# Separable image convolution with generated filters, then sampled channel whitening

A Trainium2 kernel in Tile, and a series of changes to it. Each change is traced through the code, then its result is given.

A small sine network on TensorE, ScalarE and VectorE generates two filter banks, which go to DRAM and come back as Toeplitz tiles in `toep`. Under `manual_schedule`, 32 steps of (channel group, image) run four items each: `group` multiplies the first factor of one item together with the second factor of the item two places earlier, then `store` writes the finished channels to `y_d` and queues `pack_ops`. Those ops, issued by `pack`, copy every ninth pixel into `samp[n]` by predicated copies, nine per batch, so that only the full set of nine writes every row. `covariance(n)` multiplies `samp[n]` with itself on TensorE, and `whitening` turns the accumulated `cov` into `W` and `shift` by Newton steps. `load_y` reloads 32 pieces of `y_d`, 13 of them before the last loop, into slots of the pools named in `homes`, and that loop applies `W` and `shift` in place and stores to `out`; tracked tile accesses and slot releases order the engines.

## The inputs

The reference program's inputs, by name, type and shape:

~~~text
x: float32 [4, 64, 256, 256]
L0_conv_z: float32 [1, 256, 33]
L0_conv_Xw1: float32 [33, 64]
L0_conv_Xb1: float32 [64]
L0_conv_Xw2: float32 [64, 64]
L0_conv_Xb2: float32 [64]
L0_conv_Xw3: float32 [64, 64]
L0_conv_Xb3: float32 [64]
L0_conv_Xwo: float32 [64, 64]
L0_conv_Xfreq: float32 [1, 64]
L0_conv_Yw1: float32 [33, 64]
L0_conv_Yb1: float32 [64]
L0_conv_Yw2: float32 [64, 64]
L0_conv_Yb2: float32 [64]
L0_conv_Yw3: float32 [64, 64]
L0_conv_Yb3: float32 [64]
L0_conv_Ywo: float32 [64, 64]
L0_conv_Yfreq: float32 [1, 64]
L0_conv_bias: float32 [64]
~~~

## The kernel

This version passes the check below.

~~~python
import math
from contextlib import ExitStack
import concourse.bass as bass
import concourse.tile as tile
from concourse import mybir
from concourse.masks import make_identity
from concourse._compat import with_exitstack
F32 = mybir.dt.float32
I32 = mybir.dt.int32
AF = mybir.ActivationFunctionType
ALU = mybir.AluOpType
AX = mybir.AxisListType
AFTER = mybir.DependencyInfo(mybir.DependencyClass.Sync, mybir.DependencyReason.DATA)
NB, C, L = 4, 64, 256
P, H2 = 128, 2
EMB, ORDER = 33, 64
PIX = L * L
CG = 8
HP = P // 2
STEP = 9
NJ = 29
NSAMP = (NB * PIX + STEP - 1) // STEP
EPS = 0.01
N_ITER = 5
GW = P + L
FP = 4096
TP1 = 6.28125
TP2 = 2.0 * math.pi - TP1
MAGIC = 12582912.0
@with_exitstack
def conv_whiten_kernel(ctx: ExitStack, tc: tile.TileContext, a: dict, out: bass.AP):
    nc = tc.nc
    x = a["x"]
    const = ctx.enter_context(tc.tile_pool(name="const", bufs=1))
    xpool = ctx.enter_context(tc.tile_pool(name="xpool", bufs=4))
    epool = ctx.enter_context(tc.tile_pool(name="epool", bufs=2))
    spool = ctx.enter_context(tc.tile_pool(name="spool", bufs=NB))
    tpool = ctx.enter_context(tc.tile_pool(name="tpool", bufs=3))
    o1pool = ctx.enter_context(tc.tile_pool(name="o1pool", bufs=4))
    dram = ctx.enter_context(tc.tile_pool(name="dram", bufs=1, space=bass.MemoryType.DRAM))
    psA = ctx.enter_context(tc.tile_pool(name="psA", bufs=8, space=bass.MemoryType.PSUM))
    y_d = [dram.tile([H2 * C, PIX // H2], F32, tag=f"y{n}", name=f"y_d{n}") for n in range(NB)]
    g_d = dram.tile([P, GW], F32, tag="g", name="g_d")
    g0_d = dram.tile([2, GW], F32, tag="g0", name="g0_d")
    scratch = epool.tile([P, 16, L], F32, tag="extra", name="scratch")
    zw = scratch[0:EMB, 13:15, :].rearrange("p a w -> p (a w)")[:, 0 : L + P]
    nc.sync.dma_start(out=zw, in_=a["zw"])
    cols = const.tile([P, 4], F32, tag="cols", name="cols")
    nc.scalar.dma_start(out=cols, in_=a["cols"])
    bf = const.tile([P, 3], F32, tag="bf", name="bf")
    nc.vector.memset(bf[:, 0:1], 0.0)
    nc.scalar.activation(bf[:, 1:2], bf[:, 0:1], AF.Sin)
    wbd = scratch[:, 0:2, :].rearrange("p a w -> p (a w)")[:, 0 : 3 * P]
    nc.sync.dma_start(out=wbd, in_=a["wbd"])
    decay = scratch[:, 15, :]
    mask = const.tile([P, NB, H2, STEP], I32, tag="mask", name="mask")
    bias = const.tile([P, C], F32, tag="bias", name="bias")
    def load_x(t, g, n, c):
        nc.sync.dma_start(
            out=t[:, c : c + 2],
            in_=x[n, g][:, c : c + 2],
        )
    steps = [(g, n) for g in range(C // CG - 2) for n in range(NB)]
    steps += [(g, n) for n in range(NB) for g in range(C // CG - 2, C // CG)]
    x_tiles = [xpool.tile([P, CG, H2, L], F32, tag="in", name=f"x{u}") for u in range(4)]
    for c in range(0, CG, 2):
        load_x(x_tiles[0], *steps[0], c)
        if c == 0:
            nc.sync.dma_start(out=decay, in_=a["decay"])
    nc.sync.dma_start(out=mask, in_=a["mask"])
    nc.sync.dma_start(out=bias, in_=a["bias"].partition_broadcast(P))
    ident = const.tile([P, P], F32, tag="ident", name="ident")
    make_identity(nc, ident)
    samp = []
    for n in range(NB):
        t = spool.tile([P, FP], F32, tag="samp", name=f"samp{n}")
        samp.append(
            t[:, 0 : H2 * NJ * (C + 1)].rearrange("p (b j c) -> p b j c", b=H2, j=NJ)
        )
        nc.gpsimd.memset(samp[n][:, :, :, C : C + 1], 1.0)
        nc.gpsimd.memset(samp[n][:, :, NJ - 1, 0:C], 0.0)
    rows = const.tile([P, STEP], F32, tag="rows", name="rows")
    nc.gpsimd.tensor_copy(rows, mask[:, NB - 1, 0, :])
    pick = const.tile([P, STEP, P], F32, tag="pick", name="pick")
    for s in range(STEP):
        nc.gpsimd.tensor_scalar(pick[:, s, :], ident, rows[:, s : s + 1], None, ALU.mult)
    taps = scratch[:, 11:13, :].rearrange("p a w -> p (a w)")[:, 0:GW]
    nc.gpsimd.memset(taps[:, L:GW], 0.0)
    freq = cols[:, 3:4]
    nc.vector.tensor_scalar(bf, cols[:, 0:3], freq, None, ALU.mult)
    idle = o1pool.tile([P, H2 * L], F32, tag="o1", name="idle")
    nc.vector.memset(idle, 0.0)
    def busy(times):
        p = psA.tile([P, P], F32, tag="psA", name="busy")
        for _ in range(times):
            nc.tensor.matmul(p, lhsT=idle[:, 0:P], rhs=idle[:, P : 2 * P], start=True, stop=True)
    hs, wt = [zw[:, u * P : (u + 1) * P] for u in range(2)], zw[:, L : L + P]
    for i in range(3):
        for u in range(2):
            pm = psA.tile([P, P], F32, tag="psA", name=f"pm{i}_{u}")
            nc.tensor.matmul(pm, lhsT=wt, rhs=hs[u], start=True, stop=True)
            half = slice(u * P, (u + 1) * P)
            arg, k, nxt = (scratch[:, 2 + 3 * i + v, half] for v in range(3))
            nc.scalar.activation(arg, pm, AF.Identity, bias=bf[:, i : i + 1], scale=freq)
            nc.vector.tensor_scalar(k, arg, 1.0 / (2.0 * math.pi), MAGIC, ALU.mult, ALU.add)
            nc.vector.tensor_scalar(k, k, MAGIC, None, ALU.subtract)
            for part in (TP1, TP2):
                nc.vector.scalar_tensor_tensor(arg, k, -part, arg, ALU.mult, ALU.add)
            nc.vector.tensor_scalar(arg, arg, 3.1415925, -3.1415925, ALU.min, ALU.max)
            nc.scalar.activation(nxt, arg, AF.Sin)
            hs[u] = nxt
        wt = wbd[:, i * P : (i + 1) * P]
        busy((5, 10, 9)[i])
    for u in range(2):
        half = slice(u * P, (u + 1) * P)
        pf = psA.tile([P, P], F32, tag="psA", name=f"pf{u}")
        nc.tensor.matmul(pf, lhsT=wt, rhs=hs[u], start=True, stop=True)
        nc.vector.tensor_tensor(taps[:, half], pf, decay[:, half], ALU.mult)
    nc.sync.dma_start(out=g0_d, in_=taps[0:2])
    nc.scalar.dma_start(out=g_d, in_=taps)
    busy(20)
    def new_toeplitz(g):
        return tpool.tile([P, 2, CG, L], F32, tag="toep", name=f"toep_{g}")
    def load_toeplitz(t, g, f, half, lo=0, hi=CG):
        source, row = (g0_d, 0) if (g, f, lo) == (0, 0, 0) else (g_d, f * C + g * CG + lo)
        skip = 0 if f == half else HP
        nc.sync.dma_start(
            out=t[half * HP : (half + 1) * HP, f, lo:hi, skip:],
            in_=bass.AP(
                tensor=source.tensor,
                offset=source.offset + row * GW + skip,
                ap=[[1, HP], [GW, hi - lo], [1, L - skip]],
            ),
        )
    def toeplitz_products(units, ks):
        fence = {}
        for k in ks:
            w = HP if k == L // HP - 1 else P
            for u, unit in enumerate(units):
                ends = []
                for m in range(H2):
                    for q in range(0, P, w):
                        for low in range(2):
                            ps, src, t = unit[(k + low) % 2]
                            parts = slice(low * HP, (low + 1) * HP)
                            stop = HP * k - 1 if k else None
                            mm = nc.tensor.matmul(
                                ps[q : q + w, m, HP * k : L],
                                lhsT=src[parts, k // 2, m * P + q : m * P + q + w],
                                rhs=t[parts, : stop : -1] if k else t[parts, ::-1],
                                start=(k == ks[0] and m == 0),
                                stop=(k == ks[-1] and m == H2 - 1),
                                skip_group_check=True,
                            )
                            if m == 0 and k != ks[0]:
                                tc.add_manual_dep(
                                    mm.ins, fence[u].ins.name, AFTER, reason="row tiles"
                                )
                            if m == H2 - 1:
                                ends.append(mm.ins.name)
                if k != ks[-1]:
                    fence[u] = nc.gpsimd.nop()
                    for name in ends:
                        tc.add_manual_dep(fence[u].ins, name, AFTER, reason="row tiles")
    def toeplitz_alone(jobs, which):
        fence = {}
        for step in range(L // HP):
            for m in range(H2):
                for u, (ps, src, t) in enumerate(jobs):
                    k = step ^ u
                    low = (k + which) % 2
                    parts = slice(low * HP, (low + 1) * HP)
                    stop = HP * k - 1 if k else None
                    mm = nc.tensor.matmul(
                        ps[m][:, HP * k : L],
                        lhsT=src[parts, k // 2, m * P : (m + 1) * P],
                        rhs=t[parts, : stop : -1] if k else t[parts, ::-1],
                        start=(step == 0),
                        stop=(step == L // HP - 1),
                        skip_group_check=True,
                    )
                    if step:
                        tc.add_manual_dep(mm.ins, fence[m, u].ins.name, AFTER, reason="row tiles")
                    if step < L // HP - 1:
                        fence[m, u] = nc.gpsimd.nop()
                        tc.add_manual_dep(fence[m, u].ins, mm.ins.name, AFTER, reason="row tiles")
    def half_group(item, which):
        g, n, c, xt, o1s = item
        jobs = []
        for u in range(2):
            banks = [
                psA.tile([P, L], F32, tag="psA", name=f"ph{which}_{g}_{n}_{c + u}_{m}")
                for m in range(H2)
            ]
            jobs.append((banks, (o1s[u] if which else xt[:, c + u]), toep[g][:, which, c + u, :]))
        toeplitz_alone(jobs, which)
        if which == 0:
            for u in range(2):
                o1s.append(o1pool.tile([P, H2, L], F32, tag="o1", name=f"o1_{g}_{n}_{c + u}"))
        for m in range(H2):
            for u in range(2):
                ps = jobs[u][0][m]
                if which == 0:
                    copy = nc.vector.tensor_copy if u else nc.scalar.copy
                    for to, fr in ((slice(0, HP), slice(HP, P)), (slice(HP, P), slice(0, HP))):
                        copy(o1s[u][to, m], ps[fr])
                else:
                    ch = g * CG + c + u
                    nc.vector.scalar_tensor_tensor(
                        xt[:, c + u, m], xt[:, c + u, m], bias[:, ch : ch + 1], ps,
                        ALU.mult, ALU.add,
                    )
    def pack_by_pe(g, n, yt, cs):
        pk = psA.tile([P, H2, cs.stop - cs.start, NJ], F32, tag="psA", name=f"pk_{cs.start}")
        for s in range(STEP):
            for b in range(H2):
                nj = (L - s + STEP - 1) // STEP
                nc.tensor.matmul(
                    pk[:, b, :, 0:nj],
                    lhsT=pick[:, (s - b) % STEP, :],
                    rhs=yt[:, cs, b, s : s + STEP * (nj - 1) + 1 : STEP],
                    start=(s == 0 and b == 0),
                    stop=(s == STEP - 1 and b == H2 - 1),
                    skip_group_check=True,
                )
        dst = samp[n][:, :, :, g * CG + cs.start : g * CG + cs.stop]
        nc.scalar.copy(dst[:, 0], pk[:, 0].rearrange("p c j -> p j c"))
        copy = nc.vector.tensor_copy if cs.stop == CG else nc.scalar.copy
        copy(dst[:, 1], pk[:, 1].rearrange("p c j -> p j c"))
    def pack_ops(g, n, yt, cs):
        def op(s):
            nj = (L - s + STEP - 1) // STEP
            src = yt[:, cs, :, s : s + STEP * (nj - 1) + 1 : STEP].rearrange("p c b j -> p b j c")
            dst = samp[n][:, :, 0:nj, g * CG + cs.start : g * CG + cs.stop]
            m = mask[:, n, :, s : s + 1].unsqueeze(3).to_broadcast([P, H2, nj, cs.stop - cs.start])
            nc.vector.copy_predicated(dst, m, src)
        cost = 0.3 + 1.5e-3 * H2 * NJ * (cs.stop - cs.start)
        return [(cost, lambda s=s: op(s)) for s in range(STEP)]
    cov = const.tile([P, C + 1], F32, tag="cov", name="cov")
    nc.gpsimd.memset(cov, 0.0)
    def covariance(n):
        pc = psA.tile([P, C + 1], F32, tag="psA", name=f"pc{n}")
        for b in range(H2):
            for j in range(NJ):
                half = slice(C * (j % 2), C * (j % 2 + 1))
                nc.tensor.matmul(
                    pc[half],
                    lhsT=samp[n][:, b, j, 0:C],
                    rhs=samp[n][:, b, j, :],
                    start=(b == 0 and j < 2),
                    stop=(b == H2 - 1 and j >= NJ - 2),
                    skip_group_check=True,
                )
        nc.vector.scalar_tensor_tensor(cov, pc, 1.0 / NSAMP, cov, ALU.mult, ALU.add)
    pieces = [(n, q) for n in range(NB) for q in range(PIX // H2 // FP)]
    homes = [
        {"t": (tpool, "toep"), "s": (spool, "samp"), "i": (xpool, "in"), "e": (epool, "extra")}[k]
        for k in "eetssiistiits"
    ]
    def load_y(i):
        n, q = pieces[i]
        pool, tag = homes[i % len(homes)]
        t = pool.tile([P, FP], F32, tag=tag, name=f"yi_{n}_{q}")
        nc.sync.dma_start(out=t, in_=y_d[n][:, q * FP : (q + 1) * FP])
        return t
    def load_next():
        loaded[len(loaded)] = load_y(len(loaded))
    loaded = {}
    todo = []
    pending = []
    def bank(name):
        return psA.tile([P, H2, L], F32, tag="psA", name=name)
    blocks = {}
    for g in range(1, C // CG):
        first = 16 * g - 14 if g < C // CG - 1 else 16 * g - 22
        for part in range(8):
            k = first + (part * 12 // 8 if g < C // CG - 2 else part)
            blocks[k // 4, k % 4 * 2] = (g, part)
    early = {
        (26, 4): 1, (27, 0): 1, (27, 4): 1, (28, 0): 1, (29, 6): 1, (30, 2): 1, (31, 2): 1, (31, 4): 1, (31, 6): 1
    }
    orders = [list(range(L // HP)), list(reversed(range(L // HP)))]
    def pack(time=math.inf):
        while todo and time > 0:
            cost, op = todo.pop(0)
            op()
            time -= cost
    def group(first, second):
        units = []
        g1, n1, c1, x1, o1s1 = first
        g2, n2, c2, x2, o1s2 = second
        for u in range(2):
            job2 = (bank(f"p2_{g2}_{n2}_{c2 + u}"), o1s2[u], toep[g2][:, 1, c2 + u, :])
            job1 = (bank(f"p1_{g1}_{n1}_{c1 + u}"), x1[:, c1 + u], toep[g1][:, 0, c1 + u, :])
            units.append((job1, job2))
        toeplitz_products(units, orders[0])
        orders.reverse()
        for u in range(2):
            o1 = o1pool.tile([P, H2, L], F32, tag="o1", name=f"o1_{g1}_{n1}_{c1 + u}")
            for to, fr in ((slice(0, HP), slice(HP, P)), (slice(HP, P), slice(0, HP))):
                nc.scalar.copy(o1[to], units[u][0][0][fr])
            o1s1.append(o1)
            ch = g2 * CG + c2 + u
            nc.vector.scalar_tensor_tensor(
                x2[:, c2 + u], x2[:, c2 + u], bias[:, ch : ch + 1], units[u][1][0],
                ALU.mult, ALU.add,
            )
        pack(2.5)
        store(second)
    def store(second):
        g, n, c, yt, _ = second
        last = (g, n) == steps[-1]
        for b in range(H2):
            row = b * C + g * CG + c
            nc.sync.dma_start(
                out=y_d[n][row : row + 2, :].rearrange("c (p w) -> p c w", w=L),
                in_=yt[:, c : c + 2, b],
            )
        if last and c == CG // 2 - 2 or not last and c == CG - 2:
            todo.extend(pack_ops(g, n, yt, slice(0, c + 2)))
    spins = []
    def spin(times):
        p = psA.tile([P, P], F32, tag="psA", name=f"spin{len(spins)}")
        spins.append(p)
        for _ in range(times):
            nc.tensor.matmul(p, lhsT=ident, rhs=ident, start=True, stop=True)
    room = []
    def place(width, rows=P):
        if not room or room[-1][1] + width > H2 * L:
            t = o1pool.tile([P, H2 * L], F32, tag="o1", name=f"chain{len(room)}")
            room.append([t, 0])
        t, at = room[-1]
        room[-1][1] += width
        return t[0:rows, at : at + width]
    def product(lhsT, rhs, name):
        p = psA.tile([lhsT.shape[1], rhs.shape[1]], F32, tag="psA", name=name)
        nc.tensor.matmul(p, lhsT=lhsT, rhs=rhs, start=True, stop=True)
        return p
    def whitening(i15, ones):
        one_i15 = i15[:, 0]
        pd = product(fold, cov, "pd")
        A = place(C, rows=C)
        nc.vector.scalar_tensor_tensor(A, ident[0:C, 0:C], EPS, pd[:, 0:C], ALU.mult, ALU.add)
        mean = place(1, rows=C)
        nc.scalar.copy(mean, pd[:, C : C + 1])
        sq = place(C, rows=C)
        nc.vector.tensor_tensor(sq, A, A, ALU.mult)
        pa2 = product(A, A, "pa2")
        pn = product(ones, sq, "pn")
        A1b, A2a, A2b = (place(C, rows=C) for _ in range(3))
        nc.scalar.activation(A1b, A, AF.Copy, scale=-1.125)
        nc.scalar.activation(A2a, pa2, AF.Copy, scale=-0.125)
        nc.scalar.activation(A2b, pa2, AF.Copy, scale=0.75)
        ssq, hm, s0, r, r3, h, rn = (place(1) for _ in range(7))
        nc.vector.tensor_reduce(ssq, pn, AX.X, ALU.add)
        nc.scalar.activation(s0, ssq, AF.Sqrt)
        nc.vector.tensor_scalar(hm, ssq, -0.5, None, ALU.mult)
        Ah = place(C, rows=C)
        nc.vector.tensor_scalar(Ah, A, -0.5, None, ALU.mult)
        pa3 = product(A2a, A, "pa3")
        spin(7)
        nc.vector.reciprocal(r, s0)
        nc.vector.tensor_scalar(r3, r, r, r, ALU.mult, ALU.mult)
        nc.vector.tensor_scalar(h, r, 1.5, None, ALU.mult)
        nc.vector.scalar_tensor_tensor(rn, r3, hm, h, ALU.mult, ALU.add)
        s1 = place(1)
        nc.scalar.activation(s1, rn, AF.Sqrt)
        rn_c = rn[0:C]
        U, V = (place(C, rows=C) for _ in range(2))
        Ts, Ms, Zs, Qs = ([place(w, rows=C) for _ in range(2)] for w in (C, C, C + 1, C))
        nc.vector.scalar_tensor_tensor(U, pa3, rn_c, A2b, ALU.mult, ALU.add)
        nc.vector.scalar_tensor_tensor(V, U, rn_c, A1b, ALU.mult, ALU.add)
        T, M, Z = Ts[0], Ms[0], Zs[0]
        nc.vector.scalar_tensor_tensor(T, V, rn_c, one_i15, ALU.mult, ALU.add)
        nc.vector.tensor_scalar(M, V, rn_c, -2.0, ALU.mult, ALU.mult)
        r1, s2, rs, nrs = (place(1) for _ in range(4))
        steps_rs = [
            lambda: nc.vector.reciprocal(r1, s1),
            lambda: nc.vector.scalar_tensor_tensor(s2, rn, r1, s1, ALU.mult, ALU.add),
            lambda: nc.vector.tensor_scalar(rs, s2, 0.5, None, ALU.mult),
            lambda: nc.vector.tensor_scalar(nrs, s2, -0.5, None, ALU.mult),
        ]
        def next_z(k, T):
            pz = product(T, Zs[(k - 1) % 2], f"pz{k}")
            nc.scalar.copy(Zs[k % 2], pz)
        before = None
        for k in range(1, N_ITER - 1):
            pq = product(T, T, f"pq{k}")
            if before is not None:
                next_z(k - 1, before)
            spin(1)
            Q = Qs[k % 2]
            nc.vector.tensor_copy(Q, pq)
            pm = product(Q, M, f"pm_{k}")
            before = T
            if k == 1:
                nc.vector.scalar_tensor_tensor(Z[:, 0:C], Ah, rn_c, one_i15, ALU.mult, ALU.add)
                pzm = product(Z[:, 0:C], mean, "pzm")
                nc.scalar.copy(Z[:, C : C + 1], pzm)
            if k < N_ITER - 2:
                spin(1)
                T, M = Ts[k % 2], Ms[k % 2]
                nc.vector.scalar_tensor_tensor(T, pm, -0.5, one_i15, ALU.mult, ALU.add)
                nc.vector.tensor_copy(M, pm)
                for _ in range(2):
                    steps_rs.pop(0)()
            else:
                next_z(k, T)
                spin(1)
                T = place(2 * C, rows=C)
                nc.vector.scalar_tensor_tensor(
                    T.rearrange("p (u c) -> p u c", u=2),
                    pm.unsqueeze(1).to_broadcast([C, 2, C]), -0.5, i15, ALU.mult, ALU.add,
                )
        Z = Zs[(N_ITER - 2) % 2]
        pw = product(T, Z, "pw")
        W = place(C)
        nc.vector.tensor_scalar(W, pw[:, 0:C], rs, None, ALU.mult)
        shift = const.tile([P, 1], F32, tag="shift", name="shift")
        nc.scalar.activation(shift, pw[:, C : C + 1], AF.Copy, scale=nrs)
        return W, shift
    engines = mybir.EngineType
    with tc.manual_schedule(
        engines={engines.PE, engines.SP, engines.DVE, engines.Activation, engines.Pool}
    ):
        toep = {0: new_toeplitz(0)}
        for f, lo, hi in ((0, 0, 2), (0, 2, 4), (0, 4, 6), (1, 0, 2), (0, 6, 8), (1, 2, 4), (1, 4, 8)):
            for half in range(2):
                load_toeplitz(toep[0], 0, f, half, lo, hi)
        for c in range(0, CG, 2):
            load_x(x_tiles[1], *steps[1], c)
        for i, (g, n) in enumerate(steps):
            xt = x_tiles[i % 4]
            for c in range(0, CG, 2):
                item = (g, n, c, xt, [])
                if g == C // CG - 1 and n > 0 and c == 4:
                    covariance(n - 1)
                if len(pending) == 2:
                    group(item, pending.pop(0))
                else:
                    half_group(item, 0)
                pending.append(item)
                if i == 0 and c == 6:
                    fold = const.tile([P, C], F32, tag="fold", name="fold")
                    nc.vector.tensor_tensor(fold, ident[:, 0:C], ident[:, C:P], ALU.add)
                    nc.scalar.activation(bf[:, 0:1], samp[0][:, 0, 0, C : C + 1], AF.Sqrt)
                if i + 2 < len(steps):
                    load_x(x_tiles[(i + 2) % 4], *steps[i + 2], c)
                if (i, c) in blocks:
                    tg, part = blocks[i, c]
                    if part == 0:
                        toep[tg] = new_toeplitz(tg)
                    lo = part % 2 * CG // 2
                    load_toeplitz(toep[tg], tg, part // 4, part // 2 % 2, lo, lo + CG // 2)
                for _ in range(early.get((i, c), 0)):
                    load_next()
        g, n, c, yt, _ = pending[0]
        for item in pending:
            half_group(item, 1)
            pack(1.0)
            store(item)
        pack()
        i15 = place(2 * C, rows=C).rearrange("p (u c) -> p u c", u=2)
        for u in range(2):
            nc.vector.tensor_scalar(i15[:, u], ident[0:C, 0:C], 1.5, None, ALU.mult)
        ones = place(P, rows=C)
        nc.gpsimd.memset(ones, 1.0)
        for lo in range(CG // 2, CG, 2):
            pack_by_pe(g, n, yt, slice(lo, lo + 2))
        covariance(NB - 1)
        while len(loaded) < len(homes):
            load_next()
        W, shift = whitening(i15, ones)
    halves = [slice(u * C, (u + 1) * C) for u in range(2)]
    for i, (n, q) in enumerate(pieces):
        yt = loaded.pop(i)
        o = out[n].rearrange("b c f -> (b c) f")[:, q * FP : (q + 1) * FP]
        part = FP if 1 < i < len(pieces) - 2 else FP // 4
        for w in range(FP // 1024):
            po = [
                psA.tile([P, 512], F32, tag="psA", name=f"po_{n}_{q}_{w}_{u}") for u in range(2)
            ]
            cols = [slice((2 * w + k) * 512, (2 * w + k + 1) * 512) for k in range(2)]
            for k in range(2):
                for u in range(2):
                    nc.tensor.matmul(
                        po[u][halves[k]], lhsT=W[halves[u]], rhs=yt[halves[u], cols[k]],
                        start=True, stop=True,
                    )
            for k in range(2):
                nc.scalar.activation(
                    yt[halves[0], cols[k]], po[0][halves[k]], AF.Identity, bias=shift[halves[k]]
                )
                nc.vector.tensor_scalar(
                    yt[halves[1], cols[k]], po[1][halves[k]], shift[halves[k]], None, ALU.add
                )
            end = (w + 1) * 1024
            if end % part == 0:
                nc.gpsimd.dma_start(out=o[:, end - part : end], in_=yt[:, end - part : end])
        if i + len(homes) < len(pieces):
            loaded[i + len(homes)] = load_y(i + len(homes))
def _constants():
    import numpy as np
    t = np.linspace(0.0, 1.0, L).astype(np.float32)
    lo, hi = math.log(0.01) / 1.5, math.log(0.01) / 0.3
    deltas = np.linspace(lo, hi, C).astype(np.float32)
    d = np.exp(-(t[None, :] * np.abs(deltas)[:, None]).astype(np.float64))
    decay = np.concatenate([d / (2 * L), d])[:, ::-1].astype(np.float32)
    p, n, b, s = np.ogrid[0:P, 0:NB, 0:H2, 0:STEP]
    mask = ((n * PIX + (b * P + p) * L + s) % STEP == 0).astype(np.int32)
    return {"decay": decay, "mask": mask}
def _laid_out(inputs):
    import numpy as np
    def of(name):
        return [np.asarray(inputs[f"L0_conv_{f}{name}"]) for f in "XY"]
    zw = np.concatenate([np.asarray(inputs["L0_conv_z"])[0, ::-1].T] + of("w1"), axis=1)
    cols = np.stack([np.concatenate(of(k), axis=-1).reshape(P) for k in ("b1", "b2", "b3", "freq")], 1)
    wbd = np.zeros((P, 3, P), np.float32)
    for i, k in enumerate(("w2", "w3", "wo")):
        for f, w in enumerate(of(k)):
            wbd[f * ORDER : (f + 1) * ORDER, i, f * ORDER : (f + 1) * ORDER] = w
    return {"zw": zw, "cols": cols, "wbd": wbd.reshape(P, 3 * P)}
def kernel(**inputs):
    import numpy as np
    import concourse.bacc as bacc
    from concourse.bass_utils import run_bass_kernel_spmd
    x = np.asarray(inputs["x"]).reshape(NB, C // CG, CG, H2, P, L).transpose(0, 1, 4, 2, 3, 5)
    given = {"x": x, "bias": inputs["L0_conv_bias"], **_laid_out(inputs)}
    given.update(_constants())
    nc = bacc.Bacc("TRN2", target_bir_lowering=False, num_devices=1, dynamic_dma_scratch_size=1024)
    arrays, aps = {}, {}
    for k, v in given.items():
        v = np.ascontiguousarray(v)
        arrays[f"in_{k}_dram"] = v
        aps[k] = nc.dram_tensor(
            f"in_{k}_dram", v.shape, mybir.dt.from_np(v.dtype), kind="ExternalInput"
        ).ap()
    out = nc.dram_tensor("out_0_dram", (NB, H2, C, PIX // H2), F32, kind="ExternalOutput").ap()
    with tile.TileContext(nc) as tc:
        conv_whiten_kernel(tc, aps, out)
    r = run_bass_kernel_spmd(nc, [arrays], core_ids=[0])
    y = np.asarray(r.results[0]["out_0_dram"]).reshape(NB, H2, C, PIX // H2)
    return np.ascontiguousarray(y.transpose(0, 2, 1, 3)).reshape(NB, C, L, L)
~~~

## The check

Each version is built for the chip and then run in the instruction-level simulator with its race detector on. The run must end, and the outputs must be finite and agree with the reference within bounds. A version can fail by a data race (a PSUM bank conflict among them), a semaphore race, a deadlock, NaN or inf, wrong values, a read of memory that it has not written, or a refusal by the build. The simulator fills memory that was never written with NaN and refuses most reads of bytes that still belong to an earlier tile. Tile gives a tile its slot at its first write; tiles of one tag take their slots in the order in which the code first writes them, while other ready work may be reordered; a deadlock over slots is found when the kernel is built.

## Change 1, to the kernel above

~~~diff
--- before.py
+++ after.py
@@ -255,7 +255,7 @@
     pieces = [(n, q) for n in range(NB) for q in range(PIX // H2 // FP)]
     homes = [
         {"t": (tpool, "toep"), "s": (spool, "samp"), "i": (xpool, "in"), "e": (epool, "extra")}[k]
-        for k in "eetssiistiits"
+        for k in "eetssiistitis"
     ]
     def load_y(i):
         n, q = pieces[i]
@@ -305,19 +305,21 @@
                 x2[:, c2 + u], x2[:, c2 + u], bias[:, ch : ch + 1], units[u][1][0],
                 ALU.mult, ALU.add,
             )
-        pack(2.5)
         store(second)
+        pack(2.92)
     def store(second):
         g, n, c, yt, _ = second
-        last = (g, n) == steps[-1]
+        halves = g >= C // CG - 2
         for b in range(H2):
             row = b * C + g * CG + c
             nc.sync.dma_start(
                 out=y_d[n][row : row + 2, :].rearrange("c (p w) -> p c w", w=L),
                 in_=yt[:, c : c + 2, b],
             )
-        if last and c == CG // 2 - 2 or not last and c == CG - 2:
-            todo.extend(pack_ops(g, n, yt, slice(0, c + 2)))
+        if c == CG - 2 and (g, n) != steps[-1]:
+            todo.extend(pack_ops(g, n, yt, slice(CG // 2 if halves else 0, CG)))
+        elif c == CG // 2 - 2 and halves:
+            todo.extend(pack_ops(g, n, yt, slice(0, CG // 2)))
     spins = []
     def spin(times):
         p = psA.tile([P, P], F32, tag="psA", name=f"spin{len(spins)}")
@@ -433,7 +435,7 @@
             xt = x_tiles[i % 4]
             for c in range(0, CG, 2):
                 item = (g, n, c, xt, [])
-                if g == C // CG - 1 and n > 0 and c == 4:
+                if g == C // CG - 1 and n > 0 and c == 0:
                     covariance(n - 1)
                 if len(pending) == 2:
                     group(item, pending.pop(0))
@@ -462,11 +464,12 @@
         pack()
         i15 = place(2 * C, rows=C).rearrange("p (u c) -> p u c", u=2)
         for u in range(2):
-            nc.vector.tensor_scalar(i15[:, u], ident[0:C, 0:C], 1.5, None, ALU.mult)
+            nc.gpsimd.tensor_scalar(i15[:, u], ident[0:C, 0:C], 1.5, None, ALU.mult)
         ones = place(P, rows=C)
         nc.gpsimd.memset(ones, 1.0)
         for lo in range(CG // 2, CG, 2):
             pack_by_pe(g, n, yt, slice(lo, lo + 2))
+        spin(4)
         covariance(NB - 1)
         while len(loaded) < len(homes):
             load_next()
~~~

The change reorders `homes`, queues `pack_ops` in channel halves for the last two groups, packs after `store` with a larger budget, moves `covariance(n - 1)` to `c == 0`, builds `i15` on the Pool engine and adds `spin(4)`. Two things are to be checked: whether every `pack_ops` write to `samp[n - 1]` is issued before `covariance(n - 1)`, and whether `load_x` overwrites channels only after their queued packs.

Write (step, c) for a place in the loop. `pack(2.92)` issues three ops of cost 0.996 or five of 0.648. An item is stored two items later, so step i queues nine half ops at (i, 6) and nine at (i+1, 2), and `pack` follows in the same `group`. Step 25 is group 7 of image 0. After (25, 6) seven of its ops wait, after (26, 0) two. At (26, 2) nine more make eleven, leaving six; (26, 4) leaves one, and `todo.pop(0)` takes it first at (26, 6). `covariance(0)` comes at (27, 0). Images 1 and 2 finish at (28, 4) and (30, 4), ahead of (29, 0) and (31, 0).

`load_x` at step i, up to 29, overwrites the tile of step i-2 and stands below `group`. Full batches up to step 23 end at (i-1, 6). Steps 24, 25, 26 and 27 issue their last packs at (25, 6), (26, 6), (27, 4) and (28, 4), while their overwrites begin at (26, 0), (27, 0), (28, 0) and (29, 0). Each load is therefore traced after those reads and waits for them.

Verdict: it passes the check.

Result: the version passed the check.

## Change 2, on top of change 1

~~~diff
--- before.py
+++ after.py
@@ -255,7 +255,7 @@
     pieces = [(n, q) for n in range(NB) for q in range(PIX // H2 // FP)]
     homes = [
         {"t": (tpool, "toep"), "s": (spool, "samp"), "i": (xpool, "in"), "e": (epool, "extra")}[k]
-        for k in "eetssiistitis"
+        for k in "eetssiistiits"
     ]
     def load_y(i):
         n, q = pieces[i]
@@ -277,14 +277,18 @@
             k = first + (part * 12 // 8 if g < C // CG - 2 else part)
             blocks[k // 4, k % 4 * 2] = (g, part)
     early = {
-        (26, 4): 1, (27, 0): 1, (27, 4): 1, (28, 0): 1, (29, 6): 1, (30, 2): 1, (31, 2): 1, (31, 4): 1, (31, 6): 1
+        (26, 4): 1, (27, 0): 1, (27, 4): 1, (28, 0): 1, (29, 0): 1, (29, 6): 1, (30, 6): 1, (31, 0): 1, (31, 2): 1, (31, 6): 1
     }
     orders = [list(range(L // HP)), list(reversed(range(L // HP)))]
+    credit = [0.0]
     def pack(time=math.inf):
-        while todo and time > 0:
+        credit[0] += time
+        while todo and credit[0] > 0:
             cost, op = todo.pop(0)
             op()
-            time -= cost
+            credit[0] -= cost
+        if not todo:
+            credit[0] = min(credit[0], 0.0)
     def group(first, second):
         units = []
         g1, n1, c1, x1, o1s1 = first
~~~

The change restores the earlier `homes` order, raises the early loads from nine to ten with three at new places, and makes `pack` carry overspent time between calls in `credit`. Two things are to be checked: whether each `load_next()` in `early` is issued after the last reader of the slot it takes, and whether `pack` under `credit` issues every write to `samp[n - 1]` before `covariance(n - 1)`.

Places are (step, c). The ten early loads take homes `eetssiisti`. `scratch`, the only earlier tile in the two `e` slots, is last read before the loop. The `t` at (27, 4) takes the slot of `toep[5]`, last read at (24, 2); the `t` at (31, 2) that of `toep[6]`, read by `group` just above it. The `s` loads at (28, 0), (29, 0) and (31, 0) stand behind `covariance` 0, 1 and 2 at (27, 0), (29, 0) and (31, 0). The `i` loads at (29, 6), (30, 6) and (31, 6) take the tiles of steps 28, 29 and 30, and so rest on those steps' packs.

Nine half ops cost 5.832 and two calls add 5.84. `credit` is -0.204 after (24, 6); from (25, 0) calls issue five and four ops in turn. Image 0's last batch is queued at (26, 2): four older ops go there, five of the nine at (26, 4), the last four at (26, 6), before (27, 0). The same count ends images 1 and 2 at (28, 6) and (30, 6), and steps 28 to 30 at (29, 6), (30, 6) and (31, 6), above `load_next()`.

Verdict: it passes the check.

Result: the version passed the check.

## Change 3, to the kernel above

~~~diff
--- before.py
+++ after.py
@@ -467,6 +467,7 @@
         nc.gpsimd.memset(ones, 1.0)
         for lo in range(CG // 2, CG, 2):
             pack_by_pe(g, n, yt, slice(lo, lo + 2))
+        spin(4)
         covariance(NB - 1)
         while len(loaded) < len(homes):
             load_next()
@@ -474,29 +475,26 @@
     halves = [slice(u * C, (u + 1) * C) for u in range(2)]
     for i, (n, q) in enumerate(pieces):
         yt = loaded.pop(i)
-        o = out[n].rearrange("b c f -> (b c) f")[:, q * FP : (q + 1) * FP]
-        part = FP if 1 < i < len(pieces) - 2 else FP // 4
+        v = yt.rearrange("p (v f) -> p v f", v=2)
+        o = out[n, q].rearrange("p (v f) -> p v f", v=2)
+        part = 512 if i == 0 else 1024 if i == 1 or i > len(pieces) - 3 else 2048
         for w in range(FP // 1024):
+            cols = slice(w * 512, (w + 1) * 512)
             po = [
                 psA.tile([P, 512], F32, tag="psA", name=f"po_{n}_{q}_{w}_{u}") for u in range(2)
             ]
-            cols = [slice((2 * w + k) * 512, (2 * w + k + 1) * 512) for k in range(2)]
             for k in range(2):
                 for u in range(2):
                     nc.tensor.matmul(
-                        po[u][halves[k]], lhsT=W[halves[u]], rhs=yt[halves[u], cols[k]],
+                        po[u][halves[k]], lhsT=W[halves[u]], rhs=v[halves[u], k, cols],
                         start=True, stop=True,
                     )
-            for k in range(2):
-                nc.scalar.activation(
-                    yt[halves[0], cols[k]], po[0][halves[k]], AF.Identity, bias=shift[halves[k]]
-                )
-                nc.vector.tensor_scalar(
-                    yt[halves[1], cols[k]], po[1][halves[k]], shift[halves[k]], None, ALU.add
-                )
-            end = (w + 1) * 1024
+            nc.scalar.activation(v[:, 0, cols], po[0], AF.Identity, bias=shift)
+            nc.vector.tensor_scalar(v[:, 1, cols], po[1], shift, None, ALU.add)
+            end = (w + 1) * 512
             if end % part == 0:
-                nc.gpsimd.dma_start(out=o[:, end - part : end], in_=yt[:, end - part : end])
+                issue = nc.sync if i == 0 or i + len(homes) >= len(pieces) else nc.gpsimd
+                issue.dma_start(out=o[:, :, end - part : end], in_=v[:, :, end - part : end])
         if i + len(homes) < len(pieces):
             loaded[i + len(homes)] = load_y(i + len(homes))
 def _constants():
@@ -535,9 +533,9 @@
         aps[k] = nc.dram_tensor(
             f"in_{k}_dram", v.shape, mybir.dt.from_np(v.dtype), kind="ExternalInput"
         ).ap()
-    out = nc.dram_tensor("out_0_dram", (NB, H2, C, PIX // H2), F32, kind="ExternalOutput").ap()
+    out = nc.dram_tensor("out_0_dram", (NB, PIX // H2 // FP, P, FP), F32, kind="ExternalOutput").ap()
     with tile.TileContext(nc) as tc:
         conv_whiten_kernel(tc, aps, out)
     r = run_bass_kernel_spmd(nc, [arrays], core_ids=[0])
-    y = np.asarray(r.results[0]["out_0_dram"]).reshape(NB, H2, C, PIX // H2)
-    return np.ascontiguousarray(y.transpose(0, 2, 1, 3)).reshape(NB, C, L, L)
+    y = np.asarray(r.results[0]["out_0_dram"]).reshape(NB, PIX // H2 // FP, H2, C, H2, FP // 2)
+    return np.ascontiguousarray(y.transpose(0, 3, 4, 1, 2, 5)).reshape(NB, C, L, L)
~~~

The change pairs the two column halves of each piece across partitions, evacuates each `po` bank with one full-height instruction, re-lays `out`, moves some stores to the sync queue and adds `spin(4)`. Two things are to be checked: whether the host `reshape` and `transpose` invert the layout written to `out`, and whether all four matmuls read `v[:, :, cols]` before the in-place writes.

Partition 64k + c of `po[u]` holds channel c, image half u, column half k. `v[:, 0, cols]` takes `po[0]` and `v[:, 1, cols]` takes `po[1]`, so `out[n, q]` at partition 64k + c and column 2048u + f holds pixel 32768u + 4096q + 2048k + f. The host's axes are (n, q, k, c, u, f); `transpose(0, 3, 4, 1, 2, 5)` gives (n, c, u, q, k, f), whose last four flatten to that pixel number. `shift` covers 128 partitions with two copies, because the last `T` is 2C wide, so the full-height bias fits both halves.

For one `w` the four matmuls read 64 partitions by 512 columns each, and the two evacuations write exactly those elements. `v[:, 0, cols]` is read by the first and second matmul, and `po[0]` needs the third; `v[:, 1, cols]` is read by the third and fourth, and `po[1]` needs the fourth. The TensorE page of the Trainium skill states that matmuls complete in program order, and the tracked write-after-read adds the same order. `spin(4)` writes only a tile of its own.

Verdict: it passes the check.

Result: the version passed the check.

## Change 4, on top of change 2

~~~diff
--- before.py
+++ after.py
@@ -255,7 +255,7 @@
     pieces = [(n, q) for n in range(NB) for q in range(PIX // H2 // FP)]
     homes = [
         {"t": (tpool, "toep"), "s": (spool, "samp"), "i": (xpool, "in"), "e": (epool, "extra")}[k]
-        for k in "eetssiistiits"
+        for k in "eetssiistitis"
     ]
     def load_y(i):
         n, q = pieces[i]
@@ -309,8 +309,8 @@
                 x2[:, c2 + u], x2[:, c2 + u], bias[:, ch : ch + 1], units[u][1][0],
                 ALU.mult, ALU.add,
             )
+        pack(2.92)
         store(second)
-        pack(2.92)
     def store(second):
         g, n, c, yt, _ = second
         halves = g >= C // CG - 2
~~~

The change swaps two letters in `homes`, and in `group` calls `pack(2.92)` before `store(second)` instead of after it. Two things are to be checked: whether every `pack_ops` write to `samp[n - 1]` queued by `store` is issued before `covariance(n - 1)` at `c == 0`, and whether each early `load_next()` with an `xpool` home follows the last queued pack that reads that slot's x tile.

Places are (step, c). `pack(2.92)` now runs before `store(second)` queues anything, so each batch starts one `group` later. Three full ops of step 23 are left for (25, 0) and bring `credit` to -0.204; from (25, 2) the calls issue five and four half ops in turn. Step 25, group 7 of image 0, queues its second half at (26, 2) after that call, making thirteen with four older ops. (26, 4) issues four and leaves nine; (26, 6) has 2.74 to spend and issues five. The ops for s = 5 to 8 remain. At (27, 0) `covariance(0)` stands above `group` and reads `samp[0][:, b, j, 0:C]`, where, for j below 28, channels 60 to 63 are unwritten in every row whose mask selects one of those four.

The swap in `homes` moves only indices 10 and 11, loaded after the loop. Of the ten early loads, the `i` load at (29, 6) takes step 28's tile while four of its packs wait for (30, 0). A slot is released after all accessors, so that load merely waits, two steps after `covariance(0)` has read unwritten bytes.

Verdict: it reads memory that it has not written, or goes out of bounds.

Result: the version read memory that it had not written, or went out of bounds.

~~~text
RuntimeError: Attempt to read data for sbuf tensor samp0_110 (id: 16) accessed memory that's partially uninitialized
~~~

## Change 5, to the kernel above

~~~diff
--- before.py
+++ after.py
@@ -388,7 +388,7 @@
             pq = product(T, T, f"pq{k}")
             if before is not None:
                 next_z(k - 1, before)
-            spin(1)
+            spin(2)
             Q = Qs[k % 2]
             nc.vector.tensor_copy(Q, pq)
             pm = product(Q, M, f"pm_{k}")
@@ -398,7 +398,7 @@
                 pzm = product(Z[:, 0:C], mean, "pzm")
                 nc.scalar.copy(Z[:, C : C + 1], pzm)
             if k < N_ITER - 2:
-                spin(1)
+                spin(2)
                 T, M = Ts[k % 2], Ms[k % 2]
                 nc.vector.scalar_tensor_tensor(T, pm, -0.5, one_i15, ALU.mult, ALU.add)
                 nc.vector.tensor_copy(M, pm)
@@ -406,7 +406,7 @@
                     steps_rs.pop(0)()
             else:
                 next_z(k, T)
-                spin(1)
+                spin(2)
                 T = place(2 * C, rows=C)
                 nc.vector.scalar_tensor_tensor(
                     T.rearrange("p (u c) -> p u c", u=2),
~~~

The change doubles the filler matmuls that three `spin` calls issue in the `whitening` iteration, from one to two each. Two things are to be checked: whether each `spin` tile holds a `psA` slot of its own that no live `product` result still needs, and whether repeated `start=True` matmuls into that one tile leave the operands and results of the `pq`, `pm` and `pz` products unchanged.

In `spin`, `p = psA.tile(` stands above `for _ in range(times)`, so a call makes one tile whatever its count. The loop over k = 1, 2, 3 makes six such calls; their matmuls go from six to twelve and their tiles stay six. `psA` has eight slots, each padded to a bank. A slot passes on only after all accessors of its tile, and `pq`, `pm` and `pz` are each read by a copy or a `scalar_tensor_tensor` issued within a few tiles of their product. No such reader needs a matmul queued behind the spin tile, so the slot wait always resolves.

Both operands of a filler are `ident`, which it only reads, and no line reads `p`. The PSUM page of the Trainium skill states that a first matmul clears written-bits over its own 2 KiB bank and overwrites the data it addresses in place of adding. The second filler therefore replaces the first result in the same bank. Each `product` result still to be read lies in another bank and is one matmul with `start=True, stop=True`, so no partial sum is open there to be disturbed.

Verdict: it passes the check.

Result: the version passed the check.
